# Attention stage: bound for skipping the softmax shift, and the placement of the short-step work among the score units

A Trainium2 kernel in raw Bass, reviewed for correctness before it was run.

## The reference

~~~python
import numpy as np
import jax
import jax.numpy as jnp
def _softmax(x, axis=-1):
    return jax.nn.softmax(x, axis=axis)
def _gelu(x):
    return jax.nn.gelu(x, approximate=True)
def _silu(x):
    return jax.nn.silu(x)
def _sigmoid(x):
    return jax.nn.sigmoid(x)
def _layernorm(x, axis=-1, eps=1e-05):
    m = jnp.mean(x, axis=axis, keepdims=True)
    v = jnp.var(x, axis=axis, keepdims=True)
    return (x - m) / jnp.sqrt(v + eps)
def _scatter_add(tgt, idx, src, axis=0):
    return tgt.at[idx].add(src)
def _segment_sum(src, seg, n):
    return jax.ops.segment_sum(src, seg, n)
kernel_name = 'mk_macaron_d1_jaxref_r4_b155b3'
def setup_inputs(seed: int=0):
    np.random.seed(seed)
    _w = jnp.asarray
    def _L0_attn_setup():
        import jax, jax.numpy as jnp
        import numpy as np
        E = 256
        H = 16
        D = E // H
        K = 4
        MAX_SEQ = 2048
        ROPE_BASE = 10000.0
        SCALE = D ** (-0.5)
        def rotate_half(x):
            half = x.shape[-1] // 2
            return jnp.concatenate([-x[..., half:], x[..., :half]], axis=-1)
        def _rope_cache():
            inv_freq = 1.0 / ROPE_BASE ** (jnp.arange(0, D, 2, dtype=jnp.float32) / D)
            t = jnp.arange(MAX_SEQ, dtype=jnp.float32)
            freqs = jnp.outer(t, inv_freq)
            emb = jnp.concatenate([freqs, freqs], axis=-1)
            return (jnp.cos(emb), jnp.sin(emb))
        key = jax.random.key(seed)
        ks = jax.random.split(key, 6)
        B, S = (2, 512)
        w_scale = E ** (-0.5)
        return {'x': jax.random.normal(ks[0], (B, S, E), dtype=jnp.float32), 'Wq': jax.random.normal(ks[1], (E, E), dtype=jnp.float32) * w_scale, 'Wk': jax.random.normal(ks[2], (E, E), dtype=jnp.float32) * w_scale, 'Wv': jax.random.normal(ks[3], (E, E), dtype=jnp.float32) * w_scale, 'Wr': jax.random.normal(ks[4], (E, H * K), dtype=jnp.float32) * w_scale, 'Wo': jax.random.normal(ks[5], (E, E), dtype=jnp.float32) * w_scale}
    _L0_attn_in = _L0_attn_setup()
    def _L0_ffn_setup():
        import math
        import jax, jax.numpy as jnp
        import numpy as np
        D_MODEL = 256
        NUM_EXPERTS = 8
        D_FF_EXPERT = max(64, int(D_MODEL * 4 * 0.25))
        THRESHOLD = 0.9
        CAP_FACTOR = 1.0
        INIT_STD = 0.02
        def _xmoe_route(probs):
            N, E = probs.shape
            order = jnp.argsort(-probs, axis=-1)
            p_sorted = jnp.take_along_axis(probs, order, axis=-1)
            csum = jnp.cumsum(p_sorted, axis=-1)
            reached = (csum >= THRESHOLD).at[:, -1].set(True)
            k_idx = jnp.argmax(reached, axis=-1)
            select_prefix = jnp.arange(E)[None, :] <= k_idx[:, None]
            rows = jnp.arange(N)[:, None]
            assign_mask = jnp.zeros((N, E), dtype=bool).at[rows, order].set(select_prefix)
            rank = jnp.arange(1, E + 1, dtype=probs.dtype)[None, :]
            R_sorted = jnp.where(select_prefix, p_sorted - rank, jnp.full_like(p_sorted, -1000000000.0))
            R = jnp.zeros((N, E), dtype=probs.dtype).at[rows, order].set(R_sorted)
            capacity = int(math.ceil(N / E) * CAP_FACTOR)
            C = min(capacity, N)
            tok_order = jnp.argsort(-R, axis=0)
            topC = tok_order[:C, :]
            keep = jnp.zeros((N, E), dtype=bool).at[topC, jnp.arange(E)[None, :]].set(True)
            final_mask = assign_mask & keep
            return jnp.where(final_mask, probs, jnp.zeros_like(probs))
        key = jax.random.key(seed)
        k_x, k_g, k_w1, k_w2 = jax.random.split(key, 4)
        B, T = (4, 512)
        x = jax.random.normal(k_x, (B, T, D_MODEL), dtype=jnp.float32)
        bound = 1.0 / math.sqrt(D_MODEL)
        gate_w = jax.random.uniform(k_g, (NUM_EXPERTS, D_MODEL), minval=-bound, maxval=bound, dtype=jnp.float32)
        w1 = INIT_STD * jax.random.normal(k_w1, (NUM_EXPERTS, D_FF_EXPERT, D_MODEL), dtype=jnp.float32)
        w2 = INIT_STD * jax.random.normal(k_w2, (NUM_EXPERTS, D_MODEL, D_FF_EXPERT), dtype=jnp.float32)
        return {'x': x, 'gate_w': gate_w, 'w1': w1, 'w2': w2}
    _L0_ffn_in = _L0_ffn_setup()
    _d = {'L0_attn_x': _L0_attn_in['x'], 'L0_attn_Wq': _L0_attn_in['Wq'], 'L0_attn_Wk': _L0_attn_in['Wk'], 'L0_attn_Wv': _L0_attn_in['Wv'], 'L0_attn_Wr': _L0_attn_in['Wr'], 'L0_attn_Wo': _L0_attn_in['Wo'], 'L0_ffn_gate_w': _L0_ffn_in['gate_w'], 'L0_ffn_w1': _L0_ffn_in['w1'], 'L0_ffn_w2': _L0_ffn_in['w2']}
    _x0 = _d['L0_attn_x']
    _d['L0_attn_x'] = jax.random.normal(jax.random.fold_in(jax.random.key(seed), 1), (4, 2048, 256), dtype=_x0.dtype)
    del _x0
    return _d
def reference(L0_attn_x, L0_attn_Wq, L0_attn_Wk, L0_attn_Wv, L0_attn_Wr, L0_attn_Wo, L0_ffn_gate_w, L0_ffn_w1, L0_ffn_w2):
    def _L0_attn_ref(x, Wq, Wk, Wv, Wr, Wo):
        import jax, jax.numpy as jnp
        import numpy as np
        E = 256
        H = 16
        D = E // H
        K = 4
        MAX_SEQ = 2048
        ROPE_BASE = 10000.0
        SCALE = D ** (-0.5)
        def rotate_half(x):
            half = x.shape[-1] // 2
            return jnp.concatenate([-x[..., half:], x[..., :half]], axis=-1)
        def _rope_cache():
            inv_freq = 1.0 / ROPE_BASE ** (jnp.arange(0, D, 2, dtype=jnp.float32) / D)
            t = jnp.arange(MAX_SEQ, dtype=jnp.float32)
            freqs = jnp.outer(t, inv_freq)
            emb = jnp.concatenate([freqs, freqs], axis=-1)
            return (jnp.cos(emb), jnp.sin(emb))
        B, S, _ = x.shape
        q = (x @ Wq).reshape(B, S, H, D).transpose(0, 2, 1, 3)
        k = (x @ Wk).reshape(B, S, H, D).transpose(0, 2, 1, 3)
        v = (x @ Wv).reshape(B, S, H, D).transpose(0, 2, 1, 3)
        logits = (x @ Wr).reshape(B, S, H, K).transpose(0, 2, 1, 3)
        node_probs = jax.nn.softmax(logits, axis=-1)
        expected_pos = jnp.cumsum(node_probs, axis=2) - node_probs
        cos_c, sin_c = _rope_cache()
        pos = jnp.clip(expected_pos, 0.0, MAX_SEQ - 1)
        pf = pos.astype(jnp.int32)
        pc = jnp.minimum(pf + 1, MAX_SEQ - 1)
        frac = (pos - pf.astype(pos.dtype))[..., None]
        cos = cos_c[pf] + frac * (cos_c[pc] - cos_c[pf])
        sin = sin_c[pf] + frac * (sin_c[pc] - sin_c[pf])
        cos_w = jnp.einsum('bhsk,bhskd->bhsd', node_probs, cos)
        sin_w = jnp.einsum('bhsk,bhskd->bhsd', node_probs, sin)
        q_r = q * cos_w + rotate_half(q) * sin_w
        k_r = k * cos_w + rotate_half(k) * sin_w
        node_w = jnp.einsum('bhik,bhjk->bhij', node_probs, node_probs)
        scores = jnp.einsum('bhid,bhjd->bhij', q_r, k_r) * SCALE
        scores = scores + jnp.log(node_w + 1e-08)
        causal = jnp.tril(jnp.ones((S, S), dtype=bool))
        scores = jnp.where(causal[None, None], scores, -jnp.inf)
        attn = jax.nn.softmax(scores, axis=-1)
        out = jnp.einsum('bhij,bhjd->bhid', attn, v)
        out = out.transpose(0, 2, 1, 3).reshape(B, S, E)
        return out @ Wo
    def _L0_ffn_ref(x, gate_w, w1, w2):
        import math
        import jax, jax.numpy as jnp
        import numpy as np
        D_MODEL = 256
        NUM_EXPERTS = 8
        D_FF_EXPERT = max(64, int(D_MODEL * 4 * 0.25))
        THRESHOLD = 0.9
        CAP_FACTOR = 1.0
        INIT_STD = 0.02
        def _xmoe_route(probs):
            N, E = probs.shape
            order = jnp.argsort(-probs, axis=-1)
            p_sorted = jnp.take_along_axis(probs, order, axis=-1)
            csum = jnp.cumsum(p_sorted, axis=-1)
            reached = (csum >= THRESHOLD).at[:, -1].set(True)
            k_idx = jnp.argmax(reached, axis=-1)
            select_prefix = jnp.arange(E)[None, :] <= k_idx[:, None]
            rows = jnp.arange(N)[:, None]
            assign_mask = jnp.zeros((N, E), dtype=bool).at[rows, order].set(select_prefix)
            rank = jnp.arange(1, E + 1, dtype=probs.dtype)[None, :]
            R_sorted = jnp.where(select_prefix, p_sorted - rank, jnp.full_like(p_sorted, -1000000000.0))
            R = jnp.zeros((N, E), dtype=probs.dtype).at[rows, order].set(R_sorted)
            capacity = int(math.ceil(N / E) * CAP_FACTOR)
            C = min(capacity, N)
            tok_order = jnp.argsort(-R, axis=0)
            topC = tok_order[:C, :]
            keep = jnp.zeros((N, E), dtype=bool).at[topC, jnp.arange(E)[None, :]].set(True)
            final_mask = assign_mask & keep
            return jnp.where(final_mask, probs, jnp.zeros_like(probs))
        B, T, D = x.shape
        N = B * T
        xf = x.reshape(N, D)
        probs = jax.nn.softmax(xf @ gate_w.T, axis=-1)
        scores_sel = _xmoe_route(probs)
        h = jax.nn.gelu(jnp.einsum('nd,efd->enf', xf, w1), approximate=False)
        y_e = jnp.einsum('enf,edf->end', h, w2)
        y = jnp.einsum('ne,end->nd', scores_sel, y_e)
        return y.reshape(B, T, D)
    x = L0_attn_x
    x = x + 0.5 * _L0_ffn_ref(_layernorm(x, axis=-1), L0_ffn_gate_w, L0_ffn_w1, L0_ffn_w2)
    x = x + _L0_attn_ref(_layernorm(x, axis=-1), L0_attn_Wq, L0_attn_Wk, L0_attn_Wv, L0_attn_Wr, L0_attn_Wo)
    x = x + 0.5 * _L0_ffn_ref(_layernorm(x, axis=-1), L0_ffn_gate_w, L0_ffn_w1, L0_ffn_w2)
    return x
_drawn_inputs = setup_inputs
def setup_inputs(seed=0):
    import zlib
    import numpy as np
    out = dict(_drawn_inputs(seed))
    spreads = {}
    factors = {'L0_ffn_gate_w': 4.147, 'L0_ffn_w1': 3.983, 'L0_ffn_w2': 3.862}
    for name, (base, spread) in spreads.items():
        noise = np.random.default_rng([zlib.crc32(name.encode()), seed]).standard_normal(out[name].shape)
        drawn = base * np.exp(spread * noise) if base else spread * noise
        out[name] = jnp.asarray(drawn.astype(out[name].dtype))
    for name, factor in factors.items():
        out[name] = (out[name] * factor).astype(out[name].dtype)
    return out
~~~

## The kernel before

This version passed the check below.

Parts that the change does not touch are left out, as marked.

~~~python
import concourse.bass as bass
from concourse import mybir
from contextlib import ExitStack
import numpy as np
F32 = mybir.dt.float32
BF16 = mybir.dt.bfloat16
I32 = mybir.dt.int32
ALU = mybir.AluOpType
ACT = mybir.ActivationFunctionType
AX = mybir.AxisListType
P = 128
D = 256
DK = D // P
LN_EPS = 1e-5
class Chain:
    def __init__(self, eng, sem):
        self.eng, self.sem, self.base, self.n = eng, sem, 0, 0
    def __call__(self, ins):
        self.add(ins)
        self.wait()
    def add(self, ins):
        ins.then_inc(self.sem, 1)
# ... lines 23 to 34 left out
def build_ffn(nc, name, src, dst, residual, gate_w, w1, w2, table):
    N = src.shape[0]
    T = N // P
    NE, F, _ = w1.shape
    FK = F // P
    CAP = -(-N // NE)
    J = CAP // P
    SLOT_LO = 32
    SLOT_HI = CAP // SLOT_LO
    ROW = table.shape[1]
    GT = 4
    G = T // GT
    XB = 6
    SB = 3
    EARLY = 6
    ZW = P - NE
    LANES = P // NE
    KEYS = N // LANES
    TH = 4
    THRESHOLD = 0.9
    NOT_CHOSEN = -8.0
    WHOLE = 2.0 ** 11
    UNIT = 2.0 ** -24
    ROUND = 1.5 * 2.0 ** 23
    ROUNDS = 9
    STEPS = [[3.0 ** (ROUNDS - 1 - n) * unit for n in range(ROUNDS)] for unit in (1.0, UNIT)]
    LOWEST = [NOT_CHOSEN * WHOLE, -0.5 / WHOLE]
    FIRST = 2
    MOVES = 16 * NE
    assert (T, NE, DK, FK, SLOT_HI, KEYS) == (64, 8, 2, 2, 32, 512)
    assert 3 ** ROUNDS > -LOWEST[0] and 3 ** ROUNDS > (1 / WHOLE - LOWEST[1]) / UNIT
    with ExitStack() as ctx:
        def sb(n, shape, dt=F32):
            return ctx.enter_context(nc.sbuf_tensor(f"{name}_{n}", shape, dt))
        def sem(n):
            return ctx.enter_context(nc.semaphore(f"{name}_{n}"))
        pair = [ctx.enter_context(nc.psum_tensor(f"{name}_pair{i}", [P, 2, 512], F32)) for i in range(2)]
        bank = [ctx.enter_context(nc.psum_tensor(f"{name}_bank{i}", [P, 512], F32)) for i in range(4)]
# ... lines 73 to 127 left out
        PK = SLOT_LO * T // 2
# ... lines 129 to 156 left out
        GATE_TURNED, LOGITS_COPIED, EXPED = 1, (2, 4), (3, 5)
        SHIFTED, ORDER_READY, SCORE_READY = (1, 2), 3, 4
        CANDS_READY, COUNTED = SCORE_READY, EXPED[1]
        TURNED = (G // 2 + 4, G + 3)
        TV, GV = T // 2, G // 2
# ... lines 162 to 207 left out
        with nc.Block() as block:
# ... lines 209 to 312 left out
            def _(act):
# ... lines 314 to 316 left out
                def root(g):
                    act.wait_ge(var_ready, g + 1)
                    act.activation(std[g % SB][:, :], var[g % SB][:, :], ACT.Sqrt).then_inc(std_ready, 1)
                def normalise(g):
                    act.wait_ge(rstd_ready, g + 1)
                    for t in range(1, GT):
# ... lines 323 to 337 left out
                for g in range(G):
                    if g + 1 < G:
                        root(g + 1)
                    normalise(g)
                    if g >= 1:
                        turn(g - 1)
# ... lines 344 to 384 left out
            def _(dve):
                ch = Chain(dve, dve_step)
                def statistics(g):
                    q = g % SB
                    dve.wait_ge(x_loaded[g % XB], g // XB * 16 + 16)
# ... lines 390 to 406 left out
                for g in range(2):
                    statistics(g)
                for g in range(G):
                    if g + 2 < G:
                        statistics(g + 2)
                    scale(g)
                def by_t(a):
# ... lines 414 to 689 left out
                            n = 2 * s + f
                            if e >= 1 or n >= 2:
                                pe.wait_ge(h_ready, e * 4 + n - 1)
                            for k in range(DK):
                                last = pe.matmul(bank[n % 2][:, :], w1T[q][:, k, f * P:(f + 1) * P],
                                                 xeT[:, k, s * 512:(s + 1) * 512], start=(k == 0), stop=(k == DK - 1))
                            last.then_inc(h_ps, 1)
                    def output(s):
                        if e == 0 and s == 0:
                            pe.wait_ge(slot_score_ready, 1)
                        for j in range(s * J // 2, (s + 1) * J // 2):
                            pe.wait_ge(h_ready, e * 4 + 2 * s + 2)
                            if e >= 1 or j >= 2:
                                pe.wait_ge(y_ready, e * J + j - 1)
                            for f in range(FK):
                                last = pe.matmul(bank[2 + j % 2][:, 0:D], hT[:, f, j * P:(j + 1) * P],
                                                 w2T[q][:, f, :], start=(f == 0), stop=(f == FK - 1))
                            last.then_inc(y_ps, 1)
                    turn_rows(0)
                    pe.wait_ge(idx_hi_ready, min(e + 2, NE))
                    hidden(0)
                    turn_rows(1)
                    output(0)
                    hidden(1)
                    output(1)
                for q in range(2):
                    slots(q)
                sum_totals(1, FIRST, NE)
                for e in range(NE):
                    expert(e)
                    if e + 2 < NE:
                        slots(e + 2)
def build_attention(nc, x, Wq, Wk, Wv, Wr, Wo, q_parts, k_parts, B):
    N = x.shape[0]
    S = N // B
    TB = S // P
    T = N // P
    H, K = 16, Wr.shape[1] // 16
    HD = D // H
    NF = HD // 2
    HK = H * K
    VW = HD + 1
    EPS = 1e-8
    HALF_SCALE = HD ** -0.25
    LIMIT = 40.0
    MAX_POS = 2048 - 1
    ROPE_BASE = 10000.0
    PARTS = 3
    KQ = 6 * HD
    KS = KQ + 2
    Q_ROWS = [(0, 3, 0), (3, 2, 0), (5, 1, 0)]
    K_ROWS = [(0, 3, 0), (3, 2, 1), (5, 1, 2)]
    CH = 4
    HALF = P // 2
    NC = TB // CH
    HEADS = B * H
    G = 2
    GP = G * P
    PB = TB // G
    TP = T // G
    PHASES = [(0, 1), (2, 3)]
    LEAD = 5
    SHORT, MID, WIDE = 0, 1, 2
    N_SHORT, N_MID = 4, 7
    TAIL = TP - 4
    NK = G * HK
    NH = G * H
    NEG = -1e30
    ROUND = 1.5 * 2.0 ** 23
    PI = float(np.pi)
    TWO_PI_HI = 6.28125
    TWO_PI_LO = 2.0 * PI - TWO_PI_HI
    freq = [float(f) for f in np.float32(1.0) / np.float32(ROPE_BASE) ** (np.arange(0, HD, 2, dtype=np.float32) / HD)]
    NR = sum(1 for f in freq if f * MAX_POS > 3.0)
    assert (TB, H, K, NC, HEADS, NF, NR) == (16, 16, 4, 4, T, 8, 6) and PHASES[-1][-1] == NC - 1
    visits = []
    for b in range(B):
        for phase in PHASES:
            n = NC // (phase[-1] + 1)
            visits += [(tuple(range(b * H + h, b * H + h + n)), phase) for h in range(0, H, n)]
    V = len(visits)
    stints = [(v, e, i) for v, (heads, phase) in enumerate(visits) for e, i in enumerate(heads)]
    units, first_unit, stint_unit, end_of, pieces = [], [], [], {}, []
    for n, (v, e, i) in enumerate(stints):
        phase = visits[v][1]
        if e == 0:
            first_unit.append(len(units))
            pieces.append([(h, t, a, min(1024, (t + 1) * P - a)) for h in range(len(visits[v][0])) for c in phase
                           for t in range(CH * c, CH * c + CH) for a in range(0, (t + 1) * P, 1024)])
# ... lines 779 to 782 left out
    U = len(units)
# ... lines 784 to 808 left out
    NP = max(len(p) for p in pieces)
    NT = max(shape_of(v)[0] * shape_of(v)[2] for v in range(V))
# ... lines 811 to 825 left out
    STORE_AT = (16, 23, 53)
# ... lines 827 to 833 left out
    with ExitStack() as ctx:
        def sb(n, shape, dt=F32):
            return ctx.enter_context(nc.sbuf_tensor(f"at_{n}", shape, dt))
        def sem(n):
            return ctx.enter_context(nc.semaphore(f"at_{n}"))
        ring = [ctx.enter_context(nc.psum_tensor(f"at_ring{i}", [P, 1024], F32)) for i in range(2)]
        mix = [ctx.enter_context(nc.psum_tensor(f"at_mix{i}", [P, 512], F32)) for i in range(2)]
        side = ctx.enter_context(nc.psum_tensor("at_side", [P, 1024], F32))
# ... lines 842 to 852 left out
        freq_t = sb("freq_t", [P, NF, 1])
        cos1 = sb("cos1", [P, NF, 1])
        sin1 = sb("sin1", [P, NF, 1])
        half_pi = sb("half_pi", [P, 1])
        eps_t = sb("eps_t", [P, 1])
        w_all = sb("w_all", [P, DK, 3 * D + HK])
        wo = sb("wo", [P, DK, D])
        vo = sb("vo", [P, T, D])
        prob = sb("prob", [P, T, HK])
        xin = sb("xin", [P, G, D])
        stats = sb("stats", [P, G, 6])
        mv = sb("mv", [P, G, 2])
        var = sb("var", [P, G])
        logv = sb("logv", [P, G])
        rs0 = sb("rs0", [P, G])
        rs1 = sb("rs1", [P, G])
        xn = sb("xn", [P, G, D])
        turned = [sb(f"turned{q}", [P, G * DK, P]) for q in range(2)]
        qk = [sb(f"qk{q}", [P, G, 2 * D]) for q in range(2)]
        logit = sb("logit", [P, NK])
        small = sb("small", [P, NH])
        lexp = sb("lexp", [P, NK])
        acc = sb("acc", [P, HK])
        pos = sb("pos", [P, NK])
        pos_i = sb("pos_i", [P, NK], I32)
        base_t = sb("base_t", [P, NK])
        over_t = sb("over_t", [P, NK])
        g_t = sb("g_t", [P, NK])
        theta = sb("theta", [P, NF * NK])
        angle = sb("angle", [P, NF * NK])
        cs = sb("cs", [P, 2, NF * NK])
        prods = sb("prods", [P, 4, NF * NK])
        sums = sb("sums", [P, 4, NF * NH])
        parts = sb("parts", [P, 4, PARTS, GP], BF16)
        whole = cs[:, 0, 0:NR * NK]
        angle_abs = theta[:, :]
        cs_a, cs_b = (theta[:, n * 2 * NF * NH:(n + 1) * 2 * NF * NH] for n in range(2))
        cosw, sinw = (angle[:, n * NF * NH:(n + 1) * NF * NH] for n in range(2))
        rot_a, rot_b, qkr, squares = (prods[:, n, :] for n in range(4))
        w_in = prods[:, 0, :].rearrange("p (k n) -> p k n", k=DK)
        qT = [sb(f"qT{q}", [KS, S], BF16) for q in range(2)]
        kT = [sb(f"kT{q}", [KS, S], BF16) for q in range(2)]
        val = [sb(f"val{q}", [P, TB, K, VW]) for q in range(2)]
        NE_BUF = 5
        BURST = (range(16, 21), (0, *range(24, 32)), range(64, 73))
        ew = [sb(f"ew{n}", [P, 1024]) for n in range(NE_BUF)]
        mixed = sb("mixed", [P, CH, K, VW])
        summed = sb("summed", [P, CH, VW])
        recip = sb("recip", [P, CH])
        top = sb("top", [P, NP])
        ntop = sb("ntop", [P, NT])
        shift = sb("shift", [NT, 2, P], BF16)
        xres0 = sb("xres", [P, G, D])
        yout0 = sb("yout", [P, G, D])
        xres = [xres0[:, :, :], prods[:, 0, 0:G * D].rearrange("p (g d) -> p g d", g=G)]
        yout = [yout0[:, :, :], prods[:, 1, 0:G * D].rearrange("p (g d) -> p g d", g=G)]
        names = ("consts_ready pool_step dve_step masked w_loaded w_scaled x_loaded var_ready rs_ready xn_ready xnT_ps "
                 "turned_ready vr_ps vr_copied lg_shifted p_exped p_ready pos_ps pos_taken acc_ready "
                 "qk_ps qk_copied angle_ready trig_ready roped qkT_ps hi_ready hi_off mid_ready mid_off "
                 "lo_ready part_stored squared sq_max_ready sq_ps bounded_ready "
                 "s_ps exp_ready av_done u_taken val_ready o_ready max_ps max_taken "
                 "top_ready topT_ps shift_ready shift_loaded max_step "
                 "oT_ps oT_copied post_ps post_summed").split()
        s = {n: sem(n) for n in names}
        res_loaded = [sem(f"res_loaded{q}") for q in range(2)]
        out_stored = [sem(f"out_stored{q}") for q in range(2)]
        qk_loaded = [sem(f"qk_loaded{q}") for q in range(2)]
        x_v = x.rearrange("(t g p) d -> t p g d", g=G, p=P)
        q_pair = q_parts.rearrange("(b h) (f e) a s -> b (h f) e a s", b=B, e=2)
        k_pair = k_parts.rearrange("(b h) (f e) a s -> b (h f) e a s", b=B, e=2)
        def of_head(a, i, turn=0):
            v = a.rearrange("p (b t) (h d) -> p b t h d", b=B, h=H)
            return v[:, (i // H + turn) % B, :, i % H, :]
        def values_of(i):
            return of_head(vo[:, :, :], i, 1)
        def outputs_of(i):
            return of_head(vo[:, :, :], i)
        def values_of_pair(t):
            return of_pair(vo[:, :, :], (t + PB) % TP)
        def of_pair(a, t):
            return a[:, t * G:(t + 1) * G, :]
        def bank(n):
            return side[:, n * 512:(n + 1) * 512]
        PRIME_S, PRIME_U, PRIME_M, PRIME_E = 2, 2, 2, NE_BUF
        def schedule(lead, head_start, first_visit, unit, last_projections):
            for t in range(LEAD):
                lead(t, t - 1 if t else None)
            head_start(LEAD, LEAD - 1)
            first_visit()
# ... lines 942 to 951 left out
        with nc.Block() as block:
# ... lines 953 to 1115 left out
            def _(act):
# ... lines 1117 to 1160 left out
                    def high_part():
                        if fin is not None:
                            act.wait_ge(s["qkT_ps"], fin + 1)
                            act.wait_ge(s["part_stored"], fin * 64)
                            act.activation(parts[:, :, 0, :], side[:, :].rearrange("p (n c) -> p n c", c=GP),
                                           ACT.Copy).then_inc(s["hi_ready"], 1)
                    def middle_part():
                        if fin is not None:
                            act.wait_ge(s["hi_off"], fin + 1)
                            act.activation(parts[:, :, 1, :], side[:, :].rearrange("p (n c) -> p n c", c=GP),
                                           ACT.Copy).then_inc(s["mid_ready"], 1)
                    def low_part():
                        if fin is not None:
                            act.wait_ge(s["mid_off"], fin + 1)
                            act.activation(parts[:, :, 2, :], side[:, :].rearrange("p (n c) -> p n c", c=GP),
                                           ACT.Copy).then_inc(s["lo_ready"], 1)
                    def square():
                        if fin is not None:
                            act.wait_ge(s["roped"], fin + 1)
                            act.activation(squares, qkr, ACT.Square).then_inc(s["squared"], 1)
                    def trig():
                        if new is not None:
                            act.wait_ge(s["angle_ready"], new + 1)
                            act.wait_ge(s["consts_ready"], 2)
                            act.activation(cs[:, 1, :], angle[:, :], ACT.Sin)
                            act.activation(cs[:, 0, :], angle_abs, ACT.Sin, bias=half_pi[:, 0:1], scale=-1.0).then_inc(s["trig_ready"], 1)
                            act.preload_act_table_set("natural_log_exp_and_others")
                    def copy_qk():
                        if new is not None:
                            act.wait_ge(s["qk_ps"], new + 1)
                            if new > 1:
                                act.wait_ge(s["roped"], new - 1)
                            act.activation(qk[new % 2][:, :, :], side[:, :].rearrange("p (g c) -> p g c", g=G), ACT.Copy).then_inc(s["qk_copied"], 1)
                    def next_rsqrt():
                        if new is not None and new + 1 < TP:
                            rsqrt(new + 1)
                    return (copy_turned, copy_v_logits, copy_outputs, softmax_exp, square, high_part, middle_part, low_part, trig,
                            copy_qk, next_rsqrt)
                def lead(new, fin):
                    (copy_turned, copy_v_logits, copy_outputs, softmax_exp, square, high_part, middle_part, low_part, trig,
                     copy_qk, next_rsqrt) = steps(new, fin)
                    for step in (copy_turned, copy_v_logits, copy_qk, softmax_exp, square, high_part, middle_part, low_part,
                                 next_rsqrt, trig):
                        step()
                SHORT_AT = (3, 6, None, 8, 9, 11, 13, 15, 18, 20, 19)
                MID_AT = (4, 6, 10, 9, 15, 17, 19, 22, 26, 28, 23)
                WIDE_AT = (6, 12, 18, 17, 22, 38, 44, 52, 66, 68, 55)
                AHEAD = (0, 1, 3)
                def head_start(new, fin):
                    for n in AHEAD:
                        steps(new, fin)[n]()
                def unit(u, at, kind, new, fin, post):
                    where = (SHORT_AT, MID_AT, WIDE_AT)[kind]
                    if at in where and not (new == LEAD and where.index(at) in AHEAD):
                        steps(new, fin, post)[where.index(at)]()
                    weights(u)
                def last_projections():
                    for post in range(TAIL, TP):
                        q = post % 2
                        act.wait_ge(s["oT_ps"], post + 1)
                        act.activation(turned[q][:, :, :], bank(q).rearrange("p (n c) -> p n c", c=P),
                                       ACT.Copy).then_inc(s["oT_copied"], 1)
                schedule(lead, head_start, lambda: None, unit, last_projections)
            @block.vector
            def _(dve):
                ch = Chain(dve, s["dve_step"])
                held = {}
                dve.sem_inc(s["u_taken"], PRIME_U)
                dve.sem_inc(s["max_taken"], PRIME_M)
                ch(dve.memset(sq_max[:, :], 0.0))
                def statistics(t):
                    dve.wait_ge(s["x_loaded"], t * 16 + 16)
                    for g in range(G):
                        ch.add(dve.bn_stats(stats[:, g, :], xin[:, g, :]))
                    ch.wait()
                    for g in range(G):
                        ch.add(dve.bn_aggr(mv[:, g, :], stats[:, g, :]))
                    ch.wait()
                    dve.tensor_scalar(var[:, :], mv[:, :, 1], LN_EPS, None, ALU.add).then_inc(s["var_ready"], 1)
                def normalise(t):
                    dve.wait_ge(s["rs_ready"], t * 2 + 2)
                    dve.wait_ge(s["var_ready"], t + 1)
                    ch(dve.tensor_tensor(rs1[:, :], rs0[:, :], rs0[:, :], ALU.mult))
                    ch(dve.tensor_tensor(rs1[:, :], rs1[:, :], var[:, :], ALU.mult))
                    ch(dve.tensor_scalar(rs1[:, :], rs1[:, :], -0.5, 1.5, ALU.mult, ALU.add))
                    ch(dve.tensor_tensor(rs1[:, :], rs1[:, :], rs0[:, :], ALU.mult))
                    if t > 0:
                        dve.wait_ge(s["xnT_ps"], t)
                    for g in range(G):
# ... lines 1250 to 1284 left out
                def count_turns():
                    th = theta[:, 0:NR * NK]
                    ch(dve.tensor_scalar(whole, th, 0.5 / PI, ROUND, ALU.mult, ALU.add))
                    ch(dve.tensor_scalar(whole, whole, -ROUND, None, ALU.add))
                def angles():
                    th, an = theta[:, 0:NR * NK], angle[:, 0:NR * NK]
                    ch(dve.scalar_tensor_tensor(out=an, in0=whole, scalar=-TWO_PI_HI, in1=th, op0=ALU.mult, op1=ALU.add))
# ... lines 1292 to 1341 left out
                def bound(t):
                    dve.wait_ge(s["sq_ps"], t + 1)
                    ch(dve.tensor_reduce(sq_top[:, :], side[0:1, 0:P], AX.X, ALU.max))
                    dve.tensor_scalar(bounded[:, t:t + 1], sq_top[:, :], LIMIT / 2, None, ALU.is_le).then_inc(s["bounded_ready"], 1)
                def mix_nodes(u):
                    i, c, n = stints[units[u][0]][2], units[u][1], end_of[u]
# ... lines 1348 to 1382 left out
                def find_maxima(v):
                    with dve.If(scores_bounded(dve, v, held) < 1):
                        maxima(v)
                    with dve.Else():
                        dve.sem_inc(s["max_ps"], len(pieces[v]))
                        dve.sem_inc(s["topT_ps"], 1)
                        dve.sem_inc(s["max_taken"], len(pieces[v]))
                        dve.sem_inc(s["max_step"], 2)
                        dve.sem_inc(s["top_ready"], 1)
                        dve.sem_inc(s["shift_ready"], 1)
                statistics(0)
                normalise(0)
                def head_start(new, fin):
                    if fin is not None:
                        turn_weights()
                        rotate(fin, 0)
                    shift_logits(new)
                    if fin is not None:
                        rotate(fin, 1)
                    node_softmax(new)
                    statistics(new + 1)
                    if fin is not None:
                        join_halves()
                    positions(new)
                    whole_positions()
                    first_angles(new)
                    count_turns()
                    angles()
                    absolute_angles(new)
                def lead(new, fin):
                    head_start(new, fin)
                    normalise(new + 1)
                    if fin is not None:
                        largest_squares(fin)
                        bound(fin)
                    for c in (0, 2):
                        node_products(new, c, 2)
                    for c in (0, 2):
                        node_sums(c, 2)
                AHEAD = ("weights", "rotate", "rotate_2", "join", "shift", "softmax", "positions", "whole", "first_angles",
                         "count_turns", "angles", "absolute", "statistics")
                AT = {"weights": (1, 1, 2), "rotate": (2, 2, 4), "rotate_2": (2, 6, 6), "join": (3, 7, 8), "squares": (11, 19, 44),
                      "bound": (17, 23, 58), "residual": (None, 10, 22), "shift": (6, 5, 14), "softmax": (8, 9, 18),
                      "positions": (10, 13, 28), "whole": (10, 13, 29), "first_angles": (11, 14, 31), "count_turns": (12, 15, 33),
                      "angles": (13, 16, 36), "absolute": (14, 17, 38), "statistics": (16, 18, 41), "normalise": (21, 25, 60)}
                PRODUCTS_AT = ({19: 0, 21: 2}, {28: 0, 29: 1, 30: 2, 31: 3}, {70: 0, 74: 1, 78: 2, 82: 3})
                SUMS_AT = ({20: 0, 22: 2}, {29: 0, 30: 1, 31: 2}, {72: 0, 76: 1, 80: 2, 84: 3})
                def unit(u, at, kind, new, fin, post):
                    if u + 2 in first_unit and u + 2 < U:
                        find_maxima(first_unit.index(u + 2))
                    if u - 2 in end_of:
                        mix_nodes(u - 2)
                    more = new is not None and new + 1 < TP
                    step = [name for name in AT if AT[name][kind] == at and not (new == LEAD and name in AHEAD)]
                    per = 2 if kind == SHORT else 1
                    if fin is not None:
                        if "weights" in step:
                            turn_weights()
                        if "rotate" in step:
                            rotate(fin, 0)
                        if "rotate_2" in step:
                            rotate(fin, 1)
                        if "join" in step:
                            join_halves()
                        if "squares" in step:
                            largest_squares(fin)
                        if "bound" in step:
                            bound(fin)
                    if post is not None and "residual" in step:
                        add_residual(post, 0, 1)
                    if new is not None:
                        if "shift" in step:
                            shift_logits(new)
                        if "softmax" in step:
                            node_softmax(new)
                        if "positions" in step:
                            positions(new)
                        if "whole" in step:
                            whole_positions()
                        if "first_angles" in step:
                            first_angles(new)
                        if "count_turns" in step:
                            count_turns()
                        if "angles" in step:
                            angles()
                        if "absolute" in step:
                            absolute_angles(new)
                        if at in SUMS_AT[kind]:
                            node_sums(SUMS_AT[kind][at], per)
                        if at in PRODUCTS_AT[kind]:
                            node_products(new, PRODUCTS_AT[kind][at], per)
                        if kind == MID and at == 31:
                            node_sums(3, per)
                    if more:
                        if "statistics" in step:
                            statistics(new + 1)
                        if "normalise" in step:
                            normalise(new + 1)
                def last_projections():
                    for post in range(TAIL, TP):
# ... lines 1483 to 1490 left out
            def _(pe):
# ... lines 1492 to 1626 left out
                            else:
                                pe.wait_ge(s["qk_copied"], TP)
                            if post is not None:
                                pe.wait_ge(s["post_summed"], post + 1)
                            for n in range(4):
                                for g in range(G):
                                    at = (g * 4 + n) * P
                                    lastm = pe.matmul(side[:, n * GP + g * P:n * GP + (g + 1) * P], qkr[:, at:at + P], ident[:, :],
                                                      is_transpose=True, start=(n % 2 == 0 and g == 0), stop=False, skip_group_check=True)
                            lastm.then_inc(s["qkT_ps"], 1)
                    def take_off(a):
                        for b in range(2):
                            for h in range(0, P, HALF):
                                lastm = pe.matmul(side[h:h + HALF, b * 512:(b + 1) * 512], minus_b[:, h:h + HALF],
                                                  parts[:, 2 * b:2 * b + 2, a, :], start=False, stop=True, skip_group_check=True)
                        return lastm
                    def take_high_off():
                        if fin is not None:
                            pe.wait_ge(s["hi_ready"], fin + 1)
                            take_off(0).then_inc(s["hi_off"], 1)
                    def take_middle_off():
                        if fin is not None:
                            pe.wait_ge(s["mid_ready"], fin + 1)
                            take_off(1).then_inc(s["mid_off"], 1)
                    def turn_squares():
                        if fin is not None:
                            pe.wait_ge(s["lo_ready"], fin + 1)
                            pe.wait_ge(s["sq_max_ready"], fin + 1)
                            pe.transpose(side[0:1, 0:P], sq_max[:, :], ident[:, :]).then_inc(s["sq_ps"], 1)
                    def project_qk():
                        if new is not None:
                            if early:
                                pe.wait_ge(s["vr_copied"], new * 2 + 2)
                            else:
                                pe.wait_ge(s["bounded_ready"], fin + 1)
                            project(0, 2 * D).then_inc(s["qk_ps"], 1)
                    return (turn_inputs, project_values, turn_outputs, output, sums_before, turn_rotated, take_high_off,
                            take_middle_off, turn_squares, project_qk)
                def lead(new, fin):
                    (turn_inputs, project_values, turn_outputs, output, sums_before, turn_rotated, take_high_off,
                     take_middle_off, turn_squares, project_qk) = steps(new, fin, early=True)
                    for step in (turn_inputs, project_values, project_qk, sums_before, turn_rotated, take_high_off,
                                 take_middle_off, turn_squares):
                        step()
                SHORT_AT = (1, 4, None, None, 8, 9, 11, 13, 14, 16)
                MID_AT = (1, 3, 7, 9, 12, 14, 16, 19, 22, 24)
                WIDE_AT = (2, 8, 14, 20, 26, 34, 40, 48, 56, 64)
                AHEAD = (0, 1, 4)
                def head_start(new, fin):
                    for n in AHEAD:
                        steps(new, fin)[n]()
                weighed = [0]
                def weigh_until(u):
                    while weighed[0] <= u:
                        weighted(weighed[0])
                        weighed[0] += 1
                def unit(u, at, kind, new, fin, post):
                    if u + 2 < U:
                        if u + 2 in first_unit:
                            begin_visit(first_unit.index(u + 2))
                        scores(u + 2)
                    weigh_until(u - 1)
                    where = (SHORT_AT, MID_AT, WIDE_AT)[kind]
                    if at in where and not (new == LEAD and where.index(at) in AHEAD):
                        steps(new, fin, post)[where.index(at)]()
                    if at in BURST[kind]:
                        weigh_until(u)
                def project_output(q, at):
                    for g in range(G):
                        for k in range(DK):
                            for h in range(0, P, HALF):
                                lastm = pe.matmul(side[h:h + HALF, at * 512 + g * D:at * 512 + (g + 1) * D], turned[q][:, g * DK + k, h:h + HALF],
                                                  wo[:, k, :], start=(k == 0), stop=(k == DK - 1), skip_group_check=True)
                    return lastm
                def first_visit():
                    pe.wait_ge(s["consts_ready"], 3)
                    begin_visit(0)
                    for u in range(2):
                        scores(u)
                def last_projections():
                    weigh_until(U - 1)
                    def turn_output(post):
                        q = post % 2
                        pe.wait_ge(s["o_ready"], blocks_until(post))
                        pe.wait_ge(s["post_summed"], post - 1 if post > TAIL else post)
                        for g in range(G):
                            for k in range(DK):
                                lastm = pe.transpose(side[:, q * 512 + (g * DK + k) * P:q * 512 + (g * DK + k + 1) * P],
                                                     vo[:, post * G + g, k * P:(k + 1) * P], ident[:, :])
# ... lines 1716 to 1723 left out
def macaron_block(nc, x, Wq, Wk, Wv, Wr, Wo, gate_w, w1, w2, out):
    B, S, _ = x.shape
    x = x.rearrange("b s d -> (b s) d")
    out = out.rearrange("b s d -> (b s) d")
    N = x.shape[0]
    heads, width = 16, Wq.shape[1] // 16
    table = nc.dram_tensor("table", [N, D + w1.shape[0]], F32).ap()
    q_parts = nc.dram_tensor("q_parts", [B * heads, width, 3, S], BF16).ap()
    k_parts = nc.dram_tensor("k_parts", [B * heads, width, 3, S], BF16).ap()
# ... lines 1733 to 1735 left out
_INS = ['L0_attn_x', 'L0_attn_Wq', 'L0_attn_Wk', 'L0_attn_Wv', 'L0_attn_Wr', 'L0_attn_Wo', 'L0_ffn_gate_w', 'L0_ffn_w1', 'L0_ffn_w2']
_OUTS = [((4, 2048, 256), 'float32')]
def kernel(**inputs):
# ... lines 1739 to 1744 left out
    for name in _INS:
        a = _np.ascontiguousarray(inputs[name])
        arrays[f"in_{name}_dram"] = a
        args.append(nc.dram_tensor(f"in_{name}_dram", a.shape, _mybir.dt.from_np(a.dtype), kind="ExternalInput").ap())
    for i, (shape, dtype) in enumerate(_OUTS):
        dt = _mybir.dt.from_np(_np.dtype(dtype))
        args.append(nc.dram_tensor(f"out_{i}_dram", shape, dt, kind="ExternalOutput").ap())
# ... lines 1752 to 1756 left out
~~~

## The change

The attention stage subtracts a per-query maximum from the scores only when the largest squared norm of a half head of the rotated queries and keys exceeds `LIMIT / 2`. The limit is lowered to 1.0, so ordinary inputs take the branch that computes and subtracts the maxima. In the short projection steps, the squares turn, the QK projection, the sine evaluation, the next rsqrt, the node products and sums and the next normalisation each move about one unit later, with the burst window, so that each consumer runs after its producer.

~~~diff
--- before.py
+++ after.py
@@ -730,9 +730,9 @@
     HK = H * K
     VW = HD + 1
     EPS = 1e-8
     HALF_SCALE = HD ** -0.25
-    LIMIT = 40.0
+    LIMIT = 1.0
     MAX_POS = 2048 - 1
     ROPE_BASE = 10000.0
     PARTS = 3
     KQ = 6 * HD
@@ -893,9 +893,9 @@
         qT = [sb(f"qT{q}", [KS, S], BF16) for q in range(2)]
         kT = [sb(f"kT{q}", [KS, S], BF16) for q in range(2)]
         val = [sb(f"val{q}", [P, TB, K, VW]) for q in range(2)]
         NE_BUF = 5
-        BURST = (range(16, 21), (0, *range(24, 32)), range(64, 73))
+        BURST = (range(17, 22), (0, *range(24, 32)), range(64, 73))
         ew = [sb(f"ew{n}", [P, 1024]) for n in range(NE_BUF)]
         mixed = sb("mixed", [P, CH, K, VW])
         summed = sb("summed", [P, CH, VW])
         recip = sb("recip", [P, CH])
@@ -1201,9 +1201,9 @@
                      copy_qk, next_rsqrt) = steps(new, fin)
                     for step in (copy_turned, copy_v_logits, copy_qk, softmax_exp, square, high_part, middle_part, low_part,
                                  next_rsqrt, trig):
                         step()
-                SHORT_AT = (3, 6, None, 8, 9, 11, 13, 15, 18, 20, 19)
+                SHORT_AT = (3, 6, None, 8, 9, 11, 13, 15, 19, 20, 21)
                 MID_AT = (4, 6, 10, 9, 15, 17, 19, 22, 26, 28, 23)
                 WIDE_AT = (6, 12, 18, 17, 22, 38, 44, 52, 66, 68, 55)
                 AHEAD = (0, 1, 3)
                 def head_start(new, fin):
@@ -1423,11 +1423,11 @@
                          "count_turns", "angles", "absolute", "statistics")
                 AT = {"weights": (1, 1, 2), "rotate": (2, 2, 4), "rotate_2": (2, 6, 6), "join": (3, 7, 8), "squares": (11, 19, 44),
                       "bound": (17, 23, 58), "residual": (None, 10, 22), "shift": (6, 5, 14), "softmax": (8, 9, 18),
                       "positions": (10, 13, 28), "whole": (10, 13, 29), "first_angles": (11, 14, 31), "count_turns": (12, 15, 33),
-                      "angles": (13, 16, 36), "absolute": (14, 17, 38), "statistics": (16, 18, 41), "normalise": (21, 25, 60)}
-                PRODUCTS_AT = ({19: 0, 21: 2}, {28: 0, 29: 1, 30: 2, 31: 3}, {70: 0, 74: 1, 78: 2, 82: 3})
-                SUMS_AT = ({20: 0, 22: 2}, {29: 0, 30: 1, 31: 2}, {72: 0, 76: 1, 80: 2, 84: 3})
+                      "angles": (13, 16, 36), "absolute": (14, 17, 38), "statistics": (16, 18, 41), "normalise": (22, 25, 60)}
+                PRODUCTS_AT = ({20: 0, 22: 2}, {28: 0, 29: 1, 30: 2, 31: 3}, {70: 0, 74: 1, 78: 2, 82: 3})
+                SUMS_AT = ({21: 0, 23: 2}, {29: 0, 30: 1, 31: 2}, {72: 0, 76: 1, 80: 2, 84: 3})
                 def unit(u, at, kind, new, fin, post):
                     if u + 2 in first_unit and u + 2 < U:
                         find_maxima(first_unit.index(u + 2))
                     if u - 2 in end_of:
@@ -1667,9 +1667,9 @@
                      take_middle_off, turn_squares, project_qk) = steps(new, fin, early=True)
                     for step in (turn_inputs, project_values, project_qk, sums_before, turn_rotated, take_high_off,
                                  take_middle_off, turn_squares):
                         step()
-                SHORT_AT = (1, 4, None, None, 8, 9, 11, 13, 14, 16)
+                SHORT_AT = (1, 4, None, None, 8, 9, 11, 13, 15, 17)
                 MID_AT = (1, 3, 7, 9, 12, 14, 16, 19, 22, 24)
                 WIDE_AT = (2, 8, 14, 20, 26, 34, 40, 48, 56, 64)
                 AHEAD = (0, 1, 4)
                 def head_start(new, fin):
~~~

## The check

The check is the build for the chip, then a run in the instruction-level simulator with its race detector on. The run must end, and the outputs must be finite and agree with the reference within bounds. The ways it can end:

A. it passes
B. a data race: two accesses to the same memory (SBUF, PSUM or DRAM) that nothing orders, a PSUM bank conflict among them
C. a semaphore race: a wait that different increments can meet, or an increment or clear that is not ordered with a wait and can change what the wait sees
D. deadlock or hang: instructions wait on each other for ever, whether the build finds the cycle, the simulator stops, or the run times out
E. NaN or inf turns up in an output or on the way
F. wrong values: finite, but they differ from the reference by more than the check allows
G. a read of memory that was never written or still holds another tile's data, or an access out of bounds
H. the build refuses the kernel: no space, an operand or instruction that the hardware rules do not allow, or a check of the builder such as low-precision accumulation
I. the chip stops the program with an error

## The review, before the run

**What becomes live.** `bound` tests `sq_top <= LIMIT / 2`, formerly 20 and now 0.5. `HALF_SCALE` is 16^-0.25 = 0.5, so a 16-wide head with unit entries has a squared norm near 4, with maxima near 10 before node averaging. Formerly every visit should have taken `dve.Else()`. Now every visit should take `maxima(v)`. That path is unchanged and partly out of view, so it deserves the least trust.

**Counts in the two branches.** Else raises `max_ps` and `max_taken` by `len(pieces[v])`, `max_step` by 2, and `topT_ps`, `top_ready` and `shift_ready` by 1. The If branch must produce the same totals from PE and DVE. A phase (0,1) visit has 2 heads × 8 tiles = 16 pieces. A phase (2,3) visit has 8 tiles of 1152 to 2048 keys, two pieces each, again 16. Thus `NP` = 16 and `NT` = 16, which fits `top`, `ntop` and `shift`.

**PSUM.** `ring` takes 4 banks, `mix` 2 and `side` 2, which is all 8. Pieces up to 1024 wide with `PRIME_M` = 2 point to the ring. `begin_visit` at unit u would then need ACT to drain scores u and u+1. A deadlock needs an ACT step at u or u+1 that depends on PE or DVE work at u or later.

**Positions of visit starts.** A head has 2+4 units in the first phase and 6+8 in the second. That gives 96 units (4 short steps of 24) and 224 units (7 middle steps of 32), so `at` = 23 exists and the last `SUMS_AT` entry runs. Visits start every 12 units, so in short steps `begin_visit` and `find_maxima` fall at 10 and 22.
- At 10, ACT must pass 10 and 11. `high_part` at 11 needs `turn_rotated` from PE at 9. Safe.
- At 22, ACT has no step at 22 or 23. Its last steps are 19 (angles from DVE 14), 20 (PE 17) and 21 (statistics from DVE 16). Safe.
- In middle steps the 14-unit visits reach every even `at`. ACT 9 needs DVE 5, 17 needs PE 14, 19 needs PE 16, 22 needs PE 19, 26 needs DVE 17 and 28 needs PE 24. None depends on the visit start itself.
- In wide steps the starts are 10, 22, … 94. ACT `square` at 22 needs `join` at 8. Safe.

**Moved short steps.** `turn_squares` at 15 waits for `lo_ready` (ACT 15) and `sq_max_ready` (DVE 11). `bound` at DVE 17 waits for `sq_ps`. `project_qk` at PE 17 waits for `bounded_ready`. `copy_qk` at ACT 20 waits for `qk_ps`. The chain runs forward. Products at 20 and 22 follow `trig` at 19, and sums at 21 and 23 follow their products. `normalise` at 22 follows rsqrt at 21. The position tuples remain distinct, so `where.index(at)` is unambiguous, and the AHEAD indices are unchanged.

**Burst 17–21.** `weigh_until(20)` opens the chunk after units 18–19 and reuses the mix slot of 14–17. DVE empties that slot at unit 19, after PE weighs 17 within its own burst. No cycle. The five `ew` slots need only much older weights.

**Reuse of storage.** `qkr` and `squares` alias `prods`. They are consumed by PE 9, ACT 9 and DVE 11, and products overwrite them only at 22. `cs` and `theta` keep their DVE program order and the `trig_ready` wait. `side` passes from projection to copy to the next turn through existing semaphores. The next visit's shift write follows its piece maxima. PE computes those after scores that need the earlier shift loaded, provided the hidden score wait does that.

**Numerics.** The shift is split into two BF16 rows, common to all keys of a query, so its rounding cancels on division. Scores of this size do not underflow. Rsqrt after the sine uses the set already preloaded by `trig`.

**Doubt left.** The bodies of `maxima`, `begin_visit` and the shift DMA are hidden, so a missing wait there would surface as a hang or a race. Everything visible keeps the two branches consistent.

Chances: A 68, B 6, C 6, D 10, E 2, F 4, G 2, H 1, I 1.
Forecast: A

## The result

The version deadlocked.

~~~text
DeadlockException: Deadlock detected!
simulate(): machine quiescent with 36 timeline(s) still parked — deadlock:
  core 0 I-13793: parked on SemWait { wait: SyncWait { sync_type: semaphore, id: 187, ant_name: Some("at_max_ps"), wait_mode: sem_ge_imm, wait_value: Some(49), wait_reg: None }, receive_overhead_ns: 7 }
  core 0 I-13795: parked on DeviceAcquire { device: Engine { engine: DVE, component: WAIT_STAGE }, role: OTHER, parts: DeviceParts { mask: 65535, mode: 0 } }
  core 0 I-13797: parked on DeviceAcquire { device: Engine { engine: DVE, component: WAIT_STAGE }, role: OTHER, parts: DeviceParts { mask: 65535, mode: 0 } }
  core 0 I-13799: parked on DeviceAcquire { device: Engine { engine: DVE, component: WAIT_STAGE }, role: OTHER, parts: DeviceParts { mask: 65535, mode: 0 } }
  core 0 I-13801: parked on DeviceAcquire { device: Engine { engine: DVE, component: WAIT_STAGE }, role: OTHER, parts: DeviceParts { mask: 65535, mode: 0 } }
  core 0 I-13803: parked on DeviceAcquire { device: Engine { engine: DVE, component: WAIT_STAGE }, role: OTHER, parts: DeviceParts { mask: 65535, mode: 0 } }
  core 0 I-13805: parked on DeviceAcquire { device: Engine { engine: DVE, component: WAIT_STAGE }, role: OTHER, parts: DeviceParts { mask: 65535, mode: 0 } }
  core 0 I-13807: parked on DeviceAcquire { device: Engine { engine: DVE, component: WAIT_STAGE }, role: OTHER, parts: DeviceParts { mask: 65535, mode: 0 } }
  core 0 I-13809: parked on DeviceAcquire { device: Engine { engine: DVE, component: WAIT_STAGE }, role: OTHER, parts: DeviceParts { mask: 65535, mode: 0 } }
  core 0 I-13817: parked on DeviceAcquire { device: Engine { engine: DVE, component: ISSUE_QUEUE }, role: OTHER, parts: DeviceParts { mask: 65535, mode: 0 } }
  core 0 I-24613: parked on DeviceAcquire { device: Engine { engine: PE, component: WAIT_STAGE }, role: OTHER, parts: DeviceParts { mask: 65535, mode: 0 } }
  core 0 I-24613: parked on SemWait { wait: SyncWait { sync_type: semaphore, id: 163, ant_name: Some("at_pos_taken"), wait_mode: sem_ge_imm, wait_value: Some(7), wait_reg: None }, receive_overhead_ns: 29 }
  core 0 I-24614: parked on DeviceAcquire { device: Engine { engine: PE, component: WAIT_STAGE }, role: OTHER, parts: DeviceParts { mask: 65535, mode: 0 } }
  core 0 I-24615: parked on DeviceAcquire { device: Engine { engine: PE, component: WAIT_STAGE }, role: OTHER, parts: DeviceParts { mask: 65535, mode: 0 } }
  core 0 I-24616: parked on DeviceAcquire { device: Engine { engine: PE, component: WAIT_STAGE }, role: OTHER,
~~~

## The repair

A later version passed the same check. Against the failing version:

~~~diff
--- before.py
+++ after.py
@@ -1417,19 +1417,19 @@
                         bound(fin)
                     for c in (0, 2):
                         node_products(new, c, 2)
                     for c in (0, 2):
                         node_sums(c, 2)
                 AHEAD = ("weights", "rotate", "rotate_2", "join", "shift", "softmax", "positions", "whole", "first_angles",
                          "count_turns", "angles", "absolute", "statistics")
                 AT = {"weights": (1, 1, 2), "rotate": (2, 2, 4), "rotate_2": (2, 6, 6), "join": (3, 7, 8), "squares": (11, 19, 44),
                       "bound": (17, 23, 58), "residual": (None, 10, 22), "shift": (6, 5, 14), "softmax": (8, 9, 18),
-                      "positions": (10, 13, 28), "whole": (10, 13, 29), "first_angles": (11, 14, 31), "count_turns": (12, 15, 33),
+                      "positions": (9, 13, 28), "whole": (10, 13, 29), "first_angles": (11, 14, 31), "count_turns": (12, 15, 33),
                       "angles": (13, 16, 36), "absolute": (14, 17, 38), "statistics": (16, 18, 41), "normalise": (22, 25, 60)}
                 PRODUCTS_AT = ({20: 0, 22: 2}, {28: 0, 29: 1, 30: 2, 31: 3}, {70: 0, 74: 1, 78: 2, 82: 3})
                 SUMS_AT = ({21: 0, 23: 2}, {29: 0, 30: 1, 31: 2}, {72: 0, 76: 1, 80: 2, 84: 3})
                 def unit(u, at, kind, new, fin, post):
                     if u + 2 in first_unit and u + 2 < U:
                         find_maxima(first_unit.index(u + 2))
                     if u - 2 in end_of:
                         mix_nodes(u - 2)
                     more = new is not None and new + 1 < TP
~~~

## Why

The fault is a cycle between PE and DVE at the visit start inside a short step. `LIMIT = 1.0` brings it to life. The placements that form it, DVE `"positions": (10, 13, 28)` and PE `turn_rotated` at 9 in `SHORT_AT`, stood in the version before and were not changed.

Place the two in code order:
- **PE, short step, unit 9.** It runs `turn_rotated`, which writes all of `side`. Its wait lines are partly left out. The message shows PE parked on `at_pos_taken` at 7, which with `new + 1` counting means `new` = 6.
- **PE, unit 10.** Here `begin_visit(first_unit.index(u + 2))` produces the visit's maxima pieces in PSUM, and it comes after unit 9 in the PE stream.
- **DVE, unit 10.** The first statement of `unit` is `find_maxima(first_unit.index(u + 2))`. Only afterwards, in the same unit, comes `if "positions" in step: positions(new)`, which frees the position sums.

PE at 9 therefore waits for DVE's `positions(6)`. DVE at 10 stands in `find_maxima` before `positions(6)`, waiting for pieces from PE's `begin_visit` at 10. PE cannot reach that because it is still at 9.

The numbers agree:
- `new` starts at `LEAD` = 5 in the first short step. For that step `positions` and `sums_before` are in the two `AHEAD` lists, so `pos_taken` already stands at 6 and the step passes. The second short step has `new` = 6 and wants 7.
- A first-phase visit has 2 heads × 8 tiles of at most 1024 keys, which is 16 pieces. Visits start every 12 units and a short step has 24. Visits 1 and 2 are prepared at units 10 and 22 of the first step, visit 3 at unit 10 of the second.
- Visits 0 to 2 account for 48 counts. The wait for 49 is the first piece of visit 3.

Under the old limit, `dve.Else()` raised `max_ps` by itself. DVE did not wait for PE there, went on to `positions`, and PE's wait was met. The order was wrong all along but harmless while no visit at that place took `maxima(v)`.

**The repair.** Its single changed line moves `positions` in short steps from 10 to 9. At 9 no visit starts, so DVE runs `positions(6)` before entering `find_maxima`. PE passes `turn_rotated` and reaches `begin_visit`. The producer at PE 8 (`sums_before`) is already earlier. This cures the cycle; it does not silence a check. Middle steps (13 before 14) and wide steps (28 before 34) already had `positions` ahead of `turn_rotated`.

The repair leaves `BURST`, ACT and PE `SHORT_AT`, `PRODUCTS_AT`, `SUMS_AT` and `normalise` as the failing version had them, so those moves did not cause this deadlock. Whether they were needed for the maxima path is not settled: the failing version without them is not run.

The bodies of `positions`, `begin_visit` and `maxima`, and the line that waits on `pos_taken`, are left out above. That the waiting line belongs to `turn_rotated` is inferred from the value 7 and from the repair; that `begin_visit` makes the pieces counted by `max_ps` is inferred from `find_maxima` standing at the same units. The list of parked instructions is cut off, so the state of the other engines is not shown.

## On a chip

It would hang a chip as well: each engine runs its own instruction stream and both semaphore waits are unsatisfiable, which the Trainium skill's page on debugging hangs names as a kernel-level cause. By the code, the earlier version would meet the same cycle on inputs whose largest squared half-head norm exceeds its `LIMIT / 2`, which is 20, at that visit; not run.

## The review in hindsight

The step that went wrong is "At 10, ACT must pass 10 and 11. `high_part` at 11 needs `turn_rotated` from PE at 9. Safe." It took it for granted that `turn_rotated` at 9 would finish, because 9 is less than 10. The premise before it, "A deadlock needs an ACT step at u or u+1 that depends on PE or DVE work at u or later", left out a PE step before u that depends on DVE work at u.

The wait on `pos_taken` is in lines left out above. The placements were visible, though: DVE `positions` at 10, PE `turn_rotated` at 9, and `find_maxima` as the first call of DVE's `unit`. The review had also counted all 8 PSUM banks as taken by `ring`, `mix` and `side`. With `sums_before` at PE 8 and `turn_rotated` filling `side` at 9, asking who empties the position sums in between would have led to DVE 10.

"The chain runs forward" was tested from `turn_squares` to `copy_qk`, not for `positions` and `turn_rotated`. The review had expected every visit to take `maxima(v)` now, which visit 3 did, and had rightly placed the visit starts at 10 and 22. For middle steps it again listed only ACT steps.

## What to carry to other kernels

When a change makes a rarely taken branch the usual one, recheck every placement around it, including lines the change leaves alone: a branch that posts its own semaphores hides waits that the other branch really makes. For each new blocking wait at slot u, list the partner engine's steps that come before the one that meets it, and ask whether any waits for something the blocked engine does after that wait, in slot u or later. A smaller slot number on one engine does not show that a step will finish: its producer may sit at a larger slot on the other.
